# A change to a kernel

A Trainium2 kernel in raw Bass. Each change is traced through the code before it is run; then its result is given, and at the end why.

## The inputs

The reference program's inputs, by name, type and shape:

~~~text
L0_attn_x: float32 [16, 512, 128]
L0_attn_basis: float32 [128, 128]
L0_attn_q_coeffs: float32 [32, 128]
L0_attn_k_coeffs: float32 [32, 128]
L0_attn_v_coeffs: float32 [32, 128]
L0_attn_o_coeffs: float32 [32, 128]
L0_attn_decay_logit: float32 []
L0_attn_out_scale: float32 []
L0_ffn_router_w: float32 [128, 4]
L0_ffn_router_b: float32 [4]
L0_ffn_load_balancer: float32 [4]
L0_ffn_sw_w1: float32 [128, 512]
L0_ffn_sw_w3: float32 [128, 512]
L0_ffn_sw_w2: float32 [512, 128]
L0_ffn_me_eq_w: float32 [128, 128]
L0_ffn_me_eq_b: float32 [128]
L0_ffn_me_wv: float32 [128, 128]
L0_ffn_me_bv: float32 [128]
L0_ffn_me_wo: float32 [128, 128]
L0_ffn_me_bo: float32 [128]
L0_ffn_me_c1w: float32 [128, 256]
L0_ffn_me_c1b: float32 [256]
L0_ffn_me_c2w: float32 [256, 128]
L0_ffn_me_c2b: float32 [128]
L0_ffn_ce_syn_w: float32 [128, 128]
L0_ffn_ce_syn_b: float32 [128]
L0_ffn_ce_wv: float32 [128, 128]
L0_ffn_ce_bv: float32 [128]
L0_ffn_ce_wo: float32 [128, 128]
L0_ffn_ce_bo: float32 [128]
L0_ffn_ce_n1g: float32 [128]
L0_ffn_ce_n1b: float32 [128]
L0_ffn_ce_f1w: float32 [128, 256]
L0_ffn_ce_f1b: float32 [256]
L0_ffn_ce_f2w: float32 [256, 128]
L0_ffn_ce_f2b: float32 [128]
L0_ffn_ce_n2g: float32 [128]
L0_ffn_ce_n2b: float32 [128]
L0_ffn_ce_gen_w: float32 [128, 128]
L0_ffn_ce_gen_b: float32 [128]
L0_ffn_ml_w1: float32 [128, 512]
L0_ffn_ml_b1: float32 [512]
L0_ffn_ml_w2: float32 [512, 128]
L0_ffn_ml_b2: float32 [128]
~~~

## The kernel

This version passes the check below. Parts that the changes do not touch are left out, as marked.

~~~python
from contextlib import ExitStack
import concourse.bass as bass
from concourse import mybir
F32 = mybir.dt.float32
F32R = mybir.dt.float32r
I32 = mybir.dt.int32
ALU = mybir.AluOpType
ACT = mybir.ActivationFunctionType
AX = mybir.AxisListType
P = 128
GROUPS = 16
T = 512
NT = T // P
PAIRS = GROUPS // 2
C = 32
E = 4
I = 512
EPS = 1e-5
DMA_INC = 16
LOADS = [
# ... lines 21 to 28 stand in the diff
_at = 0
for _n, _load in enumerate(LOADS):
    _first = _at
    for _name, _width in _load:
        COL[_name] = (_at, _width)
        LOAD_OF[_name] = _n
# ... lines 35 to 37 left out
VECS = ["me_bv", "me_bo", "me_c1b0", "me_c1b1", "ce_bv", "ce_bo", "n1g", "n1b", "f1b0", "f1b1", "f2b",
        "n2g", "n2b", "ml_b10", "ml_b11", "ml_b12", "ml_b13", "ml_b2"]
ROWS = {"gen_b": (0, P), "router_b": (P, E), "balancer": (P + E, E), "decay_logit": (P + 2 * E, 1),
        "out_scale": (P + 2 * E + 1, 1), "me_c2b": (P + 2 * E + 2, P)}
RCOLS = 2 * (P + E + 1)
SPLIT, _at = {}, 0
for _name, _width in (("w1", I), ("w3", I), ("ml", I), ("f1", 2 * P), ("f2", 2 * P), ("sw2", I),
                      ("ml2", I), ("me", 2 * P), ("qk", 4 * C)):
    SPLIT[_name] = _at
    _at += _width
SCOLS = _at
WEIGHT_SPLITS = [(SPLIT["w1"], "sw_w1", 2 * I), (SPLIT["ml"], "ml_w1", I + 2 * P), (SPLIT["f2"], "f2w", 2 * P),
                 (SPLIT["sw2"], "sw_w2", I), (SPLIT["ml2"], "ml_w2", I)]
# ... lines 51 to 56 left out
assert 2 * NU % BANKS == 0
class Group:
    def __init__(self, pair, off):
        self.pair, self.off = pair, off
        self.par = off % 2
    def next(self):
        return Group(self.pair, self.off + 1)
    def prev(self):
        return Group(self.pair, self.off - 1)
    def count(self, per, n):
        return self.pair * (2 * per) + (self.off * per + n)
    def half(self, per, n):
        return self.pair * per + (self.off // 2 * per + n)
    def index(self):
        return self.pair * 2 + self.off
    def bank(self, unit):
        return (NU * self.off + UNITS.index(unit)) % BANKS
    def uses_before(self, unit):
        return self.pair * (2 * NU // BANKS) + (NU * self.off + UNITS.index(unit)) // BANKS
def two_more(g):
    return not (isinstance(g.pair, int) and g.pair == PAIRS - 1)
def wait(eng, sem, value):
    if not isinstance(value, int) or value > 0:
        eng.wait_ge(sem, value)
def build(nc: bass.Bass, x: bass.AP, weights: bass.AP, vecs: bass.AP, rows: bass.AP, out: bass.AP):
    with ExitStack() as ctx:
        def sb(name, shape, dt=F32):
            return ctx.enter_context(nc.sbuf_tensor(name, shape, dt))
        def sem(name):
            return ctx.enter_context(nc.semaphore(name))
        W = sb("W", [P, WCOLS])
        VEC = sb("VEC", [P, len(VECS)])
        ROW = sb("ROW", [P, RCOLS])
        WH = sb("WH", [P, SCOLS], F32R)
        WL = sb("WL", [P, SCOLS], F32R)
        tokw = sb("tokw", [P, TOKW])
        tokb = sb("tokb", [P, P + E])
        ident = sb("ident", [P, P])
        center = sb("center", [P, P])
        me_b = sb("me_b", [P, 2])
        gen_c = sb("gen_c", [P, P])
        gen_bias = sb("gen_bias", [P, P])
        earlier = sb("earlier", [P, E, E])
# ... lines 100 to 102 left out
        mask = sb("mask", [P, T])
        scaled = sb("scaled", [P, I])
        power = sb("power", [P, 9])
# ... lines 106 to 108 left out
        xT = [sb(f"xT{k}", [P, T]) for k in range(2)]
        xh = [sb(f"xh{k}", [P, T], F32R) for k in range(2)]
        xl = [sb(f"xl{k}", [P, T], F32R) for k in range(2)]
        z = sb("z", [P, NT, P])
        pl = sb("pl", [P, NT, P + E])
        n1 = sb("n1", [P, NT, P])
        Q = sb("Q", [3 * C, T], F32R)
        K = sb("K", [3 * C, T], F32R)
        th = sb("th", [P, NT, T])
        hid = {e: sb(f"hid{e}", [P, k, T]) for e, k in ((0, 4), (3, 4), (1, 2), (2, 2))}
        hidh, hidl = ({e: sb(f"{n}{e}", [P, k, T], F32R) for e, k in ((0, 4), (3, 4), (2, 2))}
                      for n in ("hidh", "hidl"))
        exT = sb("exT", [P, T])
        h2 = sb("h2", [P, T])
        h2h = sb("h2h", [P, T], F32R)
        h2l = sb("h2l", [P, T], F32R)
        u = sb("u", [P, T])
# ... lines 126 to 131 left out
        same = sb("same", [P, NT, E, E])
        rank = sb("rank", [P, NT, E])
        top = sb("top", [P, NT, E])
        topsum = sb("topsum", [P, NT])
        lean = sb("lean", [P, NT, E])
        tlean = sb("tlean", [P, NT, E])
# ... lines 138 to 159 stand in the diff
        ATT = ctx.enter_context(nc.psum_tensor("ATT", [P, NT, P], F32))
        qk_bank = ATT[:, :, :].rearrange("p t n -> p (t n)")
        w_loaded = [sem(f"w_loaded{n}") for n in range(len(LOADS))]
        vec_loaded = sem("vec_loaded")
        row_loaded = sem("row_loaded")
        x_loaded = [sem(f"x_loaded{k}") for k in range(2)]
        out_stored = [sem(f"out_stored{k}") for k in range(2)]
        pool_const = sem("pool_const")
        expo_ready = sem("expo_ready")
        decay_tanh = sem("decay_tanh")
        setup_mm = sem("setup_mm")
        setup_took = sem("setup_took")
        setup_dve = sem("setup_dve")
        split_high = sem("split_high")
# ... lines 174 to 180 stand in the diff
        x_normed = sem("x_normed")
        x_turned = sem("x_turned")
        x_high = sem("x_high")
        x_split = sem("x_split")
        qk_ready = sem("qk_ready")
        qk_high = sem("qk_high")
# ... lines 187 to 189 left out
        c_normed = sem("c_normed")
        c_turned = sem("c_turned")
# ... lines 192 to 214 left out
        def w(name, first=0, width=None):
            at, full = COL[name]
            return W[:, at + first:at + first + (full if width is None else width)]
        def vec(name):
            n = VECS.index(name)
            return VEC[:, n:n + 1]
        def row(name):
            at, width = ROWS[name]
# ... lines 223 to 231 stand in the diff
            turn(Group(0, 1), False, False)
            with eng.Fori(1, PAIRS - 1) as i:
                turn(Group(i, 0), False, False)
                turn(Group(i, 1), False, False)
            turn(Group(PAIRS - 1, 0), False, False)
            turn(Group(PAIRS - 1, 1), False, True)
            tail(Group(PAIRS - 1, 1))
        @block.sync
        def _(sp):
            def load_x(g):
                sp.dma_start(X[g.par][:, :, :], x[g.index()].rearrange("(t p) h -> p t h", p=P)) \
                    .then_inc(x_loaded[g.par], DMA_INC)
            sp.dma_start(ROW[:, :], rows[0:1, :].broadcast_to([P, RCOLS])).then_inc(row_loaded, DMA_INC)
            load_x(Group(0, 0))
            sp.dma_start(VEC[:, :], vecs).then_inc(vec_loaded, DMA_INC)
            for n, (a, b) in enumerate(SPAN):
                sp.dma_start(W[:, a:b], weights[:, a:b]).then_inc(w_loaded[n], DMA_INC)
            load_x(Group(0, 1))
            def store(g):
                sp.wait_ge(out_ready, g.count(1, 1))
                sp.dma_start(out[g.index()].rearrange("(t p) h -> p t h", p=P), OUT[g.par][:, :, :]) \
                    .then_inc(out_stored[g.par], DMA_INC)
            def turn(g, first, last):
                if not first:
                    store(g.prev())
                if two_more(g):
                    sp.wait_ge(att_added, g.count(1, 1))
                    load_x(Group(g.pair, g.off + 2))
            turns(sp, turn, store)
            for k in range(2):
                sp.wait_ge(out_stored[k], DMA_INC * PAIRS)
        @block.gpsimd
        def _(pool):
# ... lines 265 to 269 left out
            pool.iota(expo[:, 0:P], [[-1, P]], base=-1, channel_multiplier=1).then_inc(expo_ready, 1)
            pool.iota(expo[:, P:P + 1], [[0, 1]], base=0, channel_multiplier=1).then_inc(expo_ready, 1)
            pool.iota(expo[:, P + 1:PW], [[-1, P]], base=P - 1, channel_multiplier=0).then_inc(expo_ready, 1)
# ... lines 273 to 275 left out
            const(pool.memset(ident[:, :], 0.0))
            const(pool.affine_select(out=ident[:, :], in_=ident[:, :], compare_op=ALU.not_equal, fill=1.0, base=0,
                                     pattern=[[-1, P]], channel_multiplier=1))
            const(pool.tensor_scalar(center[:, :], ident[:, :], 1.0, -1.0 / P, ALU.mult, ALU.add))
# ... lines 280 to 282 left out
            def root(k):
                pool.tensor_tensor(veps[k][:, :], mv[k][:, :, 1], eps4[:, :], ALU.add)
                pool.drain()
                return pool.tensor_tensor(rstd[k][:, :], veps[k][:, :], nhalf[:, :], ALU.pow)
            def norm(k, src, dst, done):
                root(k)
                pool.tensor_tensor(negmean[k][:, :], mv[k][:, :, 0], minus1[:, :], ALU.mult)
                pool.drain()
                for t in range(NT):
                    pool.tensor_scalar(dst[:, t, :], src[:, t, 0:P], negmean[k][:, t:t + 1], rstd[k][:, t:t + 1],
                                       ALU.add, ALU.mult).then_inc(done, 1)
# ... lines 294 to 296 left out
            norm_x(Group(0, 0))
            for n, (first_col, name, width) in enumerate(WEIGHT_SPLITS):
                pool.wait_ge(split_high, n + 1)
                src = scaled[:, :] if name == "sw_w2" else w(name, 0, width)
                cols = slice(first_col, first_col + width)
                pool.tensor_tensor(WL[:, cols], src, WH[:, cols], ALU.subtract).then_inc(split_low, 1)
            def turn(g, first, last):
                def low(e, a, b):
# ... lines 305 to 307 left out
                    for j in range(a, b):
                        pool.tensor_tensor(hidl[e][:, j, :], hid[e][:, j, :], hidh[e][:, j, :], ALU.subtract) \
                            .then_inc(hid_low[e], 1)
                pool.wait_ge(c_stats, g.count(1, 1))
                norm("c", pl, n1, c_normed)
                if not first:
                    root_u(g.prev())
                if first:
# ... lines 316 to 322 left out
                if two_more(g):
                    norm_x(Group(g.pair, g.off + 2))
# ... lines 325 to 329 left out
        def _(act):
            act.wait_ge(row_loaded, DMA_INC)
            act.activation(power[:, 8:9], row("decay_logit"), ACT.Tanh, scale=0.5).then_inc(decay_tanh, 1)
            def take_x(g):
                act.wait_ge(x_turned, g.count(1, 1))
                act.copy(xT[g.par][:, :], TR[:, :])
                act.copy(xh[g.par][:, :], TR[:, :]).then_inc(x_high, 1)
            def high(n):
                first_col, name, width = WEIGHT_SPLITS[n]
                act.wait_ge(w_loaded[LOAD_OF[name]], DMA_INC)
                src = w(name, 0, width)
                if name == "sw_w2":
                    act.mul(scaled[:, :], src, 0.5).then_inc(half_done, 1)
                    act.wait_ge(half_done, 1)
                    src = scaled[:, :]
                act.copy(WH[:, first_col:first_col + width], src).then_inc(split_high, 1)
            high(0)
# ... lines 347 to 353 stand in the diff
                if bias is None:
                    ins = act.copy(exT[:, :], src)
                else:
                    ins = act.activation(exT[:, :], src, ACT.Identity, bias=vec(bias))
                ins.then_inc(ex_copied, 1)
            def turn(g, first, last):
                def unit(name):
                    act.wait_ge(unit_ready, g.count(NU, UNITS.index(name) + 1))
# ... lines 362 to 372 left out
                act.copy(Q[0:2 * C, :], qk_bank[0:2 * C, :])
                act.copy(Q[2 * C:3 * C, :], qk_bank[0:C, :]).then_inc(qk_high, 1)
                half_gate(0)
                act.copy(K[0:2 * C, :], qk_bank[2 * C:4 * C, :])
                act.copy(K[2 * C:3 * C, :], qk_bank[3 * C:4 * C, :]).then_inc(qk_high, 1)
                for j in range(4):
                    c, free = unit(f"c{j}")
                    act.activation(hid[3][:, j, :], c[:, :], ACT.Gelu, bias=vec(f"ml_b1{j}")).then_inc(free, 1)
                act.wait_ge(c_turned, g.count(1, 1))
                act.activation(h2[:, :], TR[:, :], ACT.Identity, bias=vec("n1b"), scale=vec("n1g")) \
# ... lines 383 to 388 left out
                for j in range(2):
                    f, free = unit(f"f1_{j}")
                    act.activation(hid[2][:, j, :], f[:, :], ACT.Relu, bias=vec(f"f1b{j}")).then_inc(free, 1)
# ... lines 392 to 403 left out
                for j in range(2):
                    m, free = unit(f"m{j}")
                    act.activation(hid[1][:, j, :], m[:, :], ACT.Gelu, bias=me_b[:, j:j + 1]).then_inc(free, 1)
            turns(act, turn, lambda g: None)
        @block.vector
        def _(dve):
            chain = [0]
            def link(ins):
                chain[0] += 1
                ins.then_inc(setup_dve, 1)
                dve.wait_ge(setup_dve, chain[0])
            def x_moments(g):
                dve.wait_ge(x_loaded[g.par], g.half(DMA_INC, DMA_INC))
                for t in range(NT):
                    dve.bn_stats(stats["x"][:, t, :], X[g.par][:, t, :])
                dve.drain()
                for t in range(NT):
                    ins = dve.bn_aggr(mv["x"][:, t, :], stats["x"][:, t, :])
                ins.then_inc(x_stats, 1)
            dve.wait_ge(expo_ready, 3)
# ... lines 424 to 430 stand in the diff
                for _ in range(count):
                    kind, n = DECAY_STEPS[decay_at[0]]
                    if decay_at[0] > 0:
                        dve.wait_ge(decay_step, decay_at[0])
                    if kind == "power" and n == 0:
                        ins = dve.tensor_scalar(power[:, 0:1], power[:, 8:9], 0.5, 0.5, ALU.mult, ALU.add)
                    elif kind == "power":
                        ins = dve.tensor_tensor(power[:, n:n + 1], power[:, n - 1:n], power[:, n - 1:n], ALU.mult)
                    elif kind == "times":
                        ins = dve.tensor_scalar(ptry[:, :], pacc[:, :], power[:, n:n + 1], None, ALU.mult)
                    else:
                        ins = dve.copy_predicated(pacc[:, :], bit[:, n, :], ptry[:, :])
# ... lines 443 to 448 stand in the diff
                dve.wait_ge(setup_mm, taken[0] + 1)
                taken[0] += 1
            def took(ins):
                ins.then_inc(setup_took, 1)
# ... lines 453 to 526 stand in the diff
                    ins = dve.scalar_tensor_tensor(out=OUT[g.par][:, t, :], in0=EX[EX_BANK[e]][:, t, :],
                                                   scalar=coef[g.par][:, t, e:e + 1], in1=OUT[g.par][:, t, :],
                                                   op0=ALU.mult, op1=ALU.add)
                ins.then_inc(ex_taken, 1)
            def expert2_scale(g):
                dve.wait_ge(u_rstd, g.count(1, 1))
                dve.wait_ge(ex_ready, g.count(E, 4))
                for t in range(NT):
                    ins = dve.scalar_tensor_tensor(out=e2[:, t, :], in0=EX[EX_BANK[2]][:, t, :],
                                                   scalar=rstd["u"][:, t:t + 1], in1=gen_bias[:, :],
                                                   op0=ALU.mult, op1=ALU.add)
# ... lines 538 to 541 left out
            def expert2_add(g):
                dve.wait_ge(ex_taken, g.count(E, 4))
                for t in range(NT):
                    ins = dve.scalar_tensor_tensor(out=OUT[g.par][:, t, :], in0=e2[:, t, :],
                                                   scalar=coef[g.par][:, t, 2:3], in1=OUT[g.par][:, t, :],
                                                   op0=ALU.mult, op1=ALU.add)
                ins.then_inc(out_ready, 1)
            def u_moments(g):
                dve.wait_ge(unit_ready, g.count(NU, NU))
# ... lines 551 to 556 stand in the diff
                ins.then_inc(u_stats, 1)
            def expert0(g):
                dve.wait_ge(ex_taken, g.count(E, 1))
                mix(g, 2, 0)
            def turn(g, first, last):
                def unit(name):
                    dve.wait_ge(unit_ready, g.count(NU, UNITS.index(name) + 1))
                    return S[g.bank(name)], released[g.bank(name)]
                if not first:
                    u_moments(g.prev())
                for t in range(NT):
# ... lines 568 to 573 stand in the diff
                    dve.bn_stats(stats["c"][:, t, :], pl[:, t, 0:P])
                dve.drain()
# ... lines 576 to 581 stand in the diff
                        sc, free = unit(f"sc{s}")
                        dve.tensor_tensor(pr[:, s, 0:n], sc[:, 0:n], mask[:, T - n:T], ALU.mult).then_inc(free, 1)
                def silu(j):
                    dve.wait_ge(th_ready, g.count(4, j + 1))
                    a, a_free = S[g.bank(f"a{j}")], released[g.bank(f"a{j}")]
                    dve.scalar_tensor_tensor(out=gate[:, j, :], in0=th[:, j, :], scalar=1.0, in1=a[:, :],
                                             op0=ALU.add, op1=ALU.mult).then_inc(a_free, 1)
                    b, b_free = unit(f"b{j}")
                    dve.wait_ge(a_free, g.uses_before(f"a{j}") + 1)
                    dve.tensor_tensor(hid[0][:, j, :], gate[:, j, :], b[:, :], ALU.mult).then_inc(b_free, 1)
                dve.wait_ge(qk_high, g.count(2, 1))
                dve.tensor_tensor(Q[C:2 * C, :], qk_bank[C:2 * C, :], Q[C:2 * C, :], ALU.subtract)
                silu(0)
# ... lines 595 to 608 stand in the diff
                    ins.then_inc(route_step, 1)
                    dve.wait_ge(route_step, g.count(ROUTE_STEPS, rs[0]))
                logit = pl[:, :, P:P + E]
                mine = logit.unsqueeze(3).broadcast_to([P, NT, E, E])
                other = logit.unsqueeze(2).broadcast_to([P, NT, E, E])
                route(dve.tensor_tensor(same[:, :, :, :], other, mine, ALU.is_equal))
                route(dve.tensor_tensor(same[:, :, :, :], same[:, :, :, :],
                                        earlier[:, :, :].unsqueeze(1).broadcast_to([P, NT, E, E]), ALU.mult))
                route(dve.tensor_tensor(more[:, :, :, :], other, mine, ALU.is_gt))
                route(dve.tensor_tensor(more[:, :, :, :], more[:, :, :, :], same[:, :, :, :], ALU.add))
                route(dve.tensor_reduce(rank[:, :, :], more[:, :, :, :], AX.X, ALU.add))
                route(dve.scalar_tensor_tensor(out=top[:, :, :], in0=rank[:, :, :], scalar=1.5, in1=logit,
                                               op0=ALU.is_lt, op1=ALU.mult))
                route(dve.tensor_reduce(topsum[:, :], top[:, :, :], AX.X, ALU.add))
                dve.scalar_tensor_tensor(out=lean[:, :, :], in0=topsum[:, :].unsqueeze(2).broadcast_to([P, NT, E]),
                                         scalar=-0.5, in1=logit, op0=ALU.mult, op1=ALU.add).then_inc(lean_ready, 1)
                route(dve.tensor_scalar(half[:, :, :], rank[:, :, :], 1.5, 0.5, ALU.is_lt, ALU.mult))
                if not first:
                    expert1(g.prev())
                    expert2_scale(g.prev())
                wait(dve, out_stored[g.par], g.half(DMA_INC, 0))
                dve.wait_ge(att_ready, g.count(1, 1))
                dve.tensor_tensor(OUT[g.par][:, :, :], ATT[:, :, :], X[g.par][:, :, :], ALU.add) \
# ... lines 632 to 634 left out
                route(dve.scalar_tensor_tensor(out=coef[g.par][:, :, :], in0=tlean[:, :, :], scalar=1.0,
                                               in1=half[:, :, :], op0=ALU.add, op1=ALU.mult))
                assert rs[0] == ROUTE_STEPS
                silu(3)
                if not first:
                    expert2_add(g.prev())
                f2, free = unit("f2")
                dve.scalar_tensor_tensor(out=u[:, :], in0=f2[:, :], scalar=vec("f2b"), in1=h2[:, :],
                                         op0=ALU.add, op1=ALU.add).then_inc(free, 1)
                dve.wait_ge(att_added, g.count(1, 1))
                for t in range(NT):
                    ins = dve.scalar_tensor_tensor(out=OUT[g.par][:, t, :], in0=row("me_c2b"),
                                                   scalar=coef[g.par][:, t, 1:2], in1=OUT[g.par][:, t, :],
                                                   op0=ALU.mult, op1=ALU.add)
                ins.then_inc(bias1_added, 1)
                if not last:
                    x_low(g.next())
                dve.wait_ge(bias1_added, g.count(1, 1))
                mix(g, 1, 3)
# ... lines 654 to 661 stand in the diff
            turns(dve, turn, tail)
        @block.tensor
        def _(pe):
# ... lines 665 to 683 stand in the diff
            setup("vo", P, vT[:, :], oT[:, :])
            def turn_x(g):
                for t in range(NT):
                    pe.wait_ge(x_normed, g.count(NT, t + 1))
# ... lines 688 to 713 stand in the diff
                    pe.wait_ge(hid_low[e], g.count(parts, j + 1))
                    wh, wl = WH[:, col + j * P:col + (j + 1) * P], WL[:, col + j * P:col + (j + 1) * P]
                    pe.matmul(bank, wh, hidh[e][:, j, :], start=(j == 0), stop=False)
                    pe.matmul(bank, wh, hidl[e][:, j, :], start=False, stop=False)
                    ins = pe.matmul(bank, wl, hidh[e][:, j, :], start=False, stop=(j == parts - 1))
                ins.then_inc(ex_summed, 1)
            def expert1(g):
# ... lines 721 to 723 left out
                for t in range(NT):
                    for j in range(2):
                        ins = pe.matmul(EX[EX_BANK[1]][:, t, :], hid[1][:, j, t * P:(t + 1) * P],
                                        w("me_c2w", j * P, P), start=(j == 0), stop=(j == 1))
                ins.then_inc(ex_ready, 1)
            def expert2(g):
                pe.wait_ge(ex_taken, g.count(E, 2))
                for t in range(NT):
                    ins = pe.matmul(EX[EX_BANK[2]][:, t, :], u[:, t * P:(t + 1) * P], gen_c[:, :],
                                    start=True, stop=True)
                ins.then_inc(ex_ready, 1)
            def expert_turn(g, n, e):
                pe.wait_ge(ex_copied, g.count(2, n))
                for t in range(NT):
                    ins = pe.transpose(EX[EX_BANK[e]][:, t, :], exT[:, t * P:(t + 1) * P], ident[:, :])
                ins.then_inc(ex_ready, 1)
            def turn(g, first, last):
# ... lines 741 to 743 left out
                def three(name, col, hi, lo):
                    bank = fill(name)
                    wh, wl = WH[:, col:col + P], WL[:, col:col + P]
# ... lines 747 to 754 left out
                        .then_inc(unit_ready, 1)
                wait(pe, att_added, g.count(1, 0))
                wh, wl = (m[:, SPLIT["qk"]:SPLIT["qk"] + 4 * C] for m in (WH, WL))
                pe.matmul(qk_bank, wh, h, start=True, stop=False)
                pe.matmul(qk_bank, wh, l, start=False, stop=False)
                pe.matmul(qk_bank, wl, h, start=False, stop=True).then_inc(qk_ready, 1)
# ... lines 761 to 780 stand in the diff
                three("f1_0", SPLIT["f1"], h2h[:, :], h2l[:, :])
                three("f1_1", SPLIT["f1"] + P, h2h[:, :], h2l[:, :])
                b = g.bank(f"sc{NT - 1}")
                pe.wait_ge(released[b], g.uses_before(f"sc{NT - 1}") + 1)
                for t in range(NT):
                    for s in range(t, NT):
                        ins = pe.matmul(ATT[:, t, :], pr[:, s, t * P:(t + 1) * P], z[:, s, :],
                                        start=(s == t), stop=(s == NT - 1))
                ins.then_inc(att_ready, 1)
                gates(2)
                gates(3)
                if first:
                    pe.wait_ge(split_low, len(WEIGHT_SPLITS))
                else:
                    pe.wait_ge(ex_taken, g.prev().count(E, 3))
                expert_sum(g, 3, 4, SPLIT["ml2"])
                bank = fill("f2")
                for j in range(2):
                    pe.wait_ge(hid_low[2], g.count(2, j + 1))
                    wh, wl = (m[:, SPLIT["f2"] + j * P:SPLIT["f2"] + (j + 1) * P] for m in (WH, WL))
# ... lines 801 to 803 left out
                ins.then_inc(unit_ready, 1)
                pe.wait_ge(h2_ready, g.count(1, 1))
                if not last:
                    turn_x(g.next())
                expert_turn(g, 1, 3)
# ... lines 809 to 814 stand in the diff
                b = g.bank("f2")
                pe.wait_ge(released[b], g.uses_before("f2") + 1)
                bank = fill("ut")
                for t in range(NT):
                    ins = pe.transpose(bank[:, t * P:(t + 1) * P], u[:, t * P:(t + 1) * P], ident[:, :])
                ins.then_inc(unit_ready, 1)
            def tail(g):
                expert1(g)
                expert2(g)
            turns(pe, turn, tail)
ROUTE_STEPS = 9
# ... lines 826 to 832 stand in the diff
    from concourse.bass_utils import run_bass_kernel_spmd
    a = {k[7:] if k.startswith("L0_ffn_") else k: np.asarray(v) for k, v in inputs.items()}
    def chunks(m):
        return np.concatenate([m[j * P:(j + 1) * P] for j in range(m.shape[0] // P)], axis=1)
    basis_t = a["L0_attn_basis"].T
    q, k = a["L0_attn_q_coeffs"].T, a["L0_attn_k_coeffs"].T
    packed = {
        "basisT": basis_t, "qkT": np.concatenate([q, q, k, k], axis=1),
        "vcT": a["L0_attn_v_coeffs"].T, "ocT": a["L0_attn_o_coeffs"].T,
        "ce_x0": np.concatenate([a["ce_syn_w"].T, a["ce_syn_b"][:, None]], axis=1),
        "ce_wv": a["ce_wv"], "ce_wo": a["ce_wo"], "router": a["router_w"], "gen_w": a["ce_gen_w"],
        "sw_w1": a["sw_w1"], "sw_w3": a["sw_w3"],
        "me_x0": np.concatenate([a["me_eq_w"].T, a["me_eq_b"][:, None]], axis=1),
        "me_wv": a["me_wv"], "me_wo": a["me_wo"], "me_c1w": a["me_c1w"],
        "ml_w1": a["ml_w1"], "f1w": a["ce_f1w"],
# ... lines 848 to 852 left out
    vecs = {"me_bv": a["me_bv"], "me_bo": a["me_bo"], "me_c1b0": c1b[0], "me_c1b1": c1b[1],
            "ce_bv": a["ce_bv"], "ce_bo": a["ce_bo"], "n1g": a["ce_n1g"], "n1b": a["ce_n1b"],
            "f1b0": f1b[0], "f1b1": f1b[1], "f2b": a["ce_f2b"], "n2g": a["ce_n2g"], "n2b": a["ce_n2b"],
            "ml_b10": mlb[0], "ml_b11": mlb[1], "ml_b12": mlb[2], "ml_b13": mlb[3],
            "ml_b2": a["ml_b2"]}
    row = np.concatenate([a["ce_gen_b"], a["router_b"], a["load_balancer"],
                          a["L0_attn_decay_logit"].reshape(1), a["L0_attn_out_scale"].reshape(1),
                          a["me_c2b"]])
    arrays = {
        "x": np.ascontiguousarray(a["L0_attn_x"]),
        "weights": np.ascontiguousarray(weights),
        "vecs": np.ascontiguousarray(np.stack([vecs[n] for n in VECS], axis=1)),
        "rows": np.ascontiguousarray(row[None, :]),
    }
    nc = bacc.Bacc("TRN2", target_bir_lowering=False, num_devices=1)
    args = [nc.dram_tensor(n, v.shape, mybir.dt.from_np(v.dtype), kind="ExternalInput").ap()
            for n, v in arrays.items()]
    out = nc.dram_tensor("out", (GROUPS, T, P), F32, kind="ExternalOutput").ap()
# ... lines 871 to 873 left out
~~~

## The check

Each version is built for the chip and then run in the instruction-level simulator with its race detector on. The run must end, and the outputs must be finite and agree with the reference within bounds. A version can fail by a data race, a semaphore race, a deadlock, NaN or inf, wrong values, a read of memory that it has not written, or a refusal by the build. The simulator fills memory that was never written with NaN and refuses most reads of bytes that still belong to an earlier tile.

## Change 1, to the kernel above

~~~diff
--- before.py
+++ after.py
@@ -21,8 +21,8 @@
     [("basisT", P), ("qkT", 4 * C), ("vcT", C), ("ocT", C), ("ce_x0", P + 1), ("ce_wv", P), ("ce_wo", P),
      ("router", E), ("gen_w", P)],
     [("sw_w1", I), ("sw_w3", I)],
+    [("ml_w1", I), ("f1w", 2 * P)],
     [("me_x0", P + 1), ("me_wv", P), ("me_wo", P), ("me_c1w", 2 * P)],
-    [("ml_w1", I), ("f1w", 2 * P)],
     [("f2w", 2 * P), ("sw_w2", I), ("me_c2w", 2 * P), ("ml_w2", I)],
 ]
 COL, LOAD_OF, SPAN = {}, {}, []
@@ -138,22 +138,19 @@
         tlean1 = sb("tlean1", [P, NT, E])
         half = sb("half", [P, NT, E])
         coef = [sb(f"coef{k}", [P, NT, E]) for k in range(2)]
-        def scratch(*shapes):
-            with ExitStack() as lent:
-                return [lent.enter_context(nc.sbuf_tensor(name, [rows_, cols] if isinstance(cols, int) else
-                                                          [rows_, *cols], dt))
-                        for name, rows_, cols, dt in shapes]
+        vT = sb("vT", [C, P])
+        oT = sb("oT", [C, P])
+        ce_x1, ce_x2, me_x1, me_x2 = (sb(name, [P, P + 1]) for name in ("ce_x1", "ce_x2", "me_x1", "me_x2"))
+        gen_s = sb("gen_s", [P, P])
+        bcast = sb("bcast", [P, 2, P])
         PW = 2 * P + 1
-        bit, expo, pacc, ptry = scratch(("bit", P, (7, PW), I32), ("expo", P, PW, I32), ("pacc", P, PW, F32),
-                                        ("ptry", P, PW, F32))
+        with ExitStack() as lent:
+            bit, expo, pacc, ptry = (lent.enter_context(nc.sbuf_tensor(name, shape, dt)) for name, shape, dt in (
+                ("bit", [P, 7, PW], I32), ("expo", [P, PW], I32), ("pacc", [P, PW], F32), ("ptry", [P, PW], F32)))
+        pr = sb("pr", [P, NT, T])
+        e2 = sb("e2", [P, NT, P])
+        sb("rest_of_powers", [P, 10 * PW - 5 * T + 4 * 8])
         gate = sb("gate", [P, 4, T])
-        e2 = sb("e2", [P, NT, P])
-        sb("rest_of_scratch", [P, 10 * PW - 5 * T + 4 * 8])
-        qk_w, vT, oT, ce_x1, ce_x2, me_x1, me_x2, me_w, gen_s, bcast = scratch(
-            ("qk_w", P, 4 * C, F32), ("vT", C, P, F32), ("oT", C, P, F32),
-            ("ce_x1", P, P + 1, F32), ("ce_x2", P, P + 1, F32), ("me_x1", P, P + 1, F32), ("me_x2", P, P + 1, F32),
-            ("me_w", P, 2 * P, F32), ("gen_s", P, P, F32), ("bcast", P, (2, P), F32))
-        pr = sb("pr", [P, NT, T])
         S = [ctx.enter_context(nc.psum_tensor(f"S{b}", [P, T], F32)) for b in range(BANKS)]
         TR = ctx.enter_context(nc.psum_tensor("TR", [P, T], F32))
         EX = [ctx.enter_context(nc.psum_tensor(f"EX{b}", [P, NT, P], F32)) for b in range(2)]
@@ -174,7 +171,6 @@
         half_done = sem("half_done")
         split_low = sem("split_low")
         decay_step = sem("decay_step")
-        setup_done = sem("setup_done")
         unit_ready = sem("unit_ready")
         released = [sem(f"released{b}") for b in range(BANKS)]
         x_stats = sem("x_stats")
@@ -223,9 +219,11 @@
             return ROW[:, at:at + width]
         ALL = [S[0], S[1], S[2], S[3], EX[0], EX[1], ATT]
         flat = [b[:, :] if len(b.shape) == 2 else b[:, :, :].rearrange("p t n -> p (t n)") for b in ALL]
-        MM = ["qk", "vT", "ce1", "oT", "me1", "ce2", "vo", "me2", "ce", "ce_b", "me", "me_b", "gen", "gen_b"]
+        FIRST = ["ce1", "vT", "qk", "oT", "ce2", "vo", "ce", "ce_b"]
+        MM = FIRST + ["me1", "gen", "me2", "gen_b", "me", "me_b"]
+        bank_of = [n % len(ALL) if n < len(FIRST) else ALL.index(EX[n % 2]) for n in range(len(MM))]
         def prod(name, rows_=P, cols=P):
-            return flat[MM.index(name) % len(ALL)][0:rows_, 0:cols]
+            return flat[bank_of[MM.index(name)]][0:rows_, 0:cols]
         block = ctx.enter_context(nc.Block())
         def turns(eng, turn, tail):
             turn(Group(0, 0), True, False)
@@ -347,7 +345,6 @@
             take_x(Group(0, 0))
             for n in range(1, len(WEIGHT_SPLITS)):
                 high(n)
-            act.wait_ge(setup_done, 1)
             def expert_copy(g, n, e, bias):
                 act.wait_ge(ex_summed, g.count(2, n))
                 src = EX[EX_BANK[e]][:, :, :].rearrange("p t n -> p (t n)")
@@ -424,7 +421,6 @@
             dve.memset(pacc[:, :], 1.0)
             for n in range(7):
                 dve.tensor_scalar(bit[:, n, :], expo[:, :], n, 1, ALU.logical_shift_right, ALU.bitwise_and)
-            x_moments(Group(0, 0))
             dve.wait_ge(decay_tanh, 1)
             decay_at = [0]
             def decay_steps(count):
@@ -443,6 +439,8 @@
                     ins.then_inc(decay_step, 1)
                     decay_at[0] += 1
             decay_steps(2)
+            x_moments(Group(0, 0))
+            decay_steps(1)
             taken = [0]
             def product(name):
                 assert MM[taken[0]] == name
@@ -453,74 +451,70 @@
                 dve.wait_ge(setup_took, taken[0])
             dve.wait_ge(vec_loaded, DMA_INC)
             dve.wait_ge(w_loaded[0], DMA_INC)
-            link(dve.tensor_scalar(gen_s[:, :], w("gen_w"), vec("n2g"), None, ALU.mult))
-            link(dve.tensor_copy(bcast[:, 1, :], vec("n2b").broadcast_to([P, P])))
             link(dve.tensor_copy(tokw[:, 2 * P:TOKW], w("router")))
             link(dve.tensor_tensor(tokb[:, P:P + E], row("router_b"), row("balancer"), ALU.add))
-            decay_steps(2)
-            product("qk")
-            took(dve.tensor_copy(qk_w[:, :], prod("qk", cols=4 * C)))
-            decay_steps(2)
-            product("vT")
-            took(dve.tensor_copy(vT[:, :], prod("vT", C)))
-            decay_steps(2)
             product("ce1")
             dve.tensor_scalar(ce_x1[:, P:P + 1], prod("ce1", cols=P + 1)[:, P:P + 1], vec("ce_bv"), None, ALU.add)
             took(dve.tensor_copy(ce_x1[:, 0:P], prod("ce1")))
-            decay_steps(2)
+            product("vT")
+            took(dve.tensor_copy(vT[:, :], prod("vT", C)))
+            product("qk")
+            qk = slice(SPLIT["qk"], SPLIT["qk"] + 4 * C)
+            link(dve.tensor_copy(WH[:, qk], prod("qk", cols=4 * C)))
+            took(dve.tensor_tensor(WL[:, qk], prod("qk", cols=4 * C), WH[:, qk], ALU.subtract))
             product("oT")
             took(dve.tensor_scalar(oT[:, :], prod("oT", C), row("out_scale")[0:C], None, ALU.mult))
-            decay_steps(2)
-            product("me1")
-            dve.tensor_scalar(me_x1[:, P:P + 1], prod("me1", cols=P + 1)[:, P:P + 1], vec("me_bv"), None, ALU.add)
-            took(dve.tensor_copy(me_x1[:, 0:P], prod("me1")))
-            decay_steps(2)
             product("ce2")
             link(dve.tensor_tensor(ce_x2[:, :], prod("ce2", cols=P + 1), w("ce_x0"), ALU.add))
             took(dve.tensor_scalar(ce_x2[:, P:P + 1], ce_x2[:, P:P + 1], vec("ce_bo"), None, ALU.add))
             link(dve.tensor_copy(bcast[:, 0, :], ce_x2[:, P:P + 1].broadcast_to([P, P])))
-            decay_steps(2)
+            assert chain[0] == CE_BIAS_LINK
             product("vo")
             took(dve.tensor_copy(tokw[:, 0:P], prod("vo")))
-            decay_steps(2)
-            product("me2")
-            dve.tensor_scalar(me_x2[:, P:P + 1], prod("me2", cols=P + 1)[:, P:P + 1], vec("me_bo"), None, ALU.add)
-            took(dve.tensor_copy(me_x2[:, 0:P], prod("me2")))
             decay_steps(2)
             product("ce")
             took(dve.tensor_copy(tokw[:, P:2 * P], prod("ce")))
             decay_steps(1)
             product("ce_b")
             took(dve.tensor_copy(tokb[:, 0:P], prod("ce_b")))
-            decay_steps(1)
-            product("me")
-            took(dve.tensor_copy(me_w[:, :], prod("me", cols=2 * P)))
-            decay_steps(1)
-            product("me_b")
-            took(dve.tensor_tensor(me_b[:, :], prod("me_b", cols=2),
-                                   VEC[:, VECS.index("me_c1b0"):VECS.index("me_c1b0") + 2], ALU.add))
-            product("gen")
-            took(dve.tensor_copy(gen_c[:, :], prod("gen")))
-            product("gen_b")
-            took(dve.tensor_tensor(gen_bias[:, :], prod("gen_b"), row("gen_b"), ALU.add))
             def x_low(g):
                 dve.wait_ge(x_high, g.count(1, 1))
                 dve.tensor_tensor(xl[g.par][:, :], TR[:, :], xh[g.par][:, :], ALU.subtract).then_inc(x_split, 1)
-            me, qk = SPLIT["me"], SPLIT["qk"]
-            dve.tensor_copy(WH[:, me:me + 2 * P], me_w[:, :])
-            link(dve.tensor_copy(WH[:, qk:qk + 4 * C], qk_w[:, :]))
             x_low(Group(0, 0))
-            dve.tensor_tensor(WL[:, me:me + 2 * P], me_w[:, :], WH[:, me:me + 2 * P], ALU.subtract)
-            dve.tensor_tensor(WL[:, qk:qk + 4 * C], qk_w[:, :], WH[:, qk:qk + 4 * C], ALU.subtract) \
-                .then_inc(setup_done, 1)
-            assert decay_at[0] == len(DECAY_STEPS)
-            dve.wait_ge(decay_step, len(DECAY_STEPS))
-            dve.tensor_scalar(mask[:, 0:P], pacc[:, P + 1:PW], pacc[:, P:P + 1], power[:, 8:9], ALU.mult, ALU.mult)
-            dve.tensor_scalar(mask[:, P:2 * P], pacc[:, P + 1:PW], pacc[:, P:P + 1], power[:, 7:8],
-                              ALU.mult, ALU.mult)
-            dve.tensor_scalar(mask[:, 2 * P:3 * P], pacc[:, P + 1:PW], pacc[:, P:P + 1], None, ALU.mult)
-            link(dve.tensor_scalar(ptry[:, 0:P], expo[:, 0:P], 0.0, None, ALU.is_ge))
-            link(dve.tensor_tensor(mask[:, 3 * P:T], pacc[:, 0:P], ptry[:, 0:P], ALU.mult))
+            link(dve.tensor_scalar(gen_s[:, :], w("gen_w"), vec("n2g"), None, ALU.mult))
+            link(dve.tensor_copy(bcast[:, 1, :], vec("n2b").broadcast_to([P, P])))
+            assert chain[0] == GEN_LINK
+            def fold_first():
+                dve.wait_ge(w_loaded[LOAD_OF["me_x0"]], DMA_INC)
+                product("me1")
+                dve.tensor_scalar(me_x1[:, P:P + 1], prod("me1", cols=P + 1)[:, P:P + 1], vec("me_bv"), None, ALU.add)
+                took(dve.tensor_copy(me_x1[:, 0:P], prod("me1")))
+                product("gen")
+                took(dve.tensor_copy(gen_c[:, :], prod("gen")))
+            def fold_second():
+                product("me2")
+                dve.tensor_scalar(me_x2[:, P:P + 1], prod("me2", cols=P + 1)[:, P:P + 1], vec("me_bo"), None, ALU.add)
+                took(dve.tensor_copy(me_x2[:, 0:P], prod("me2")))
+                product("gen_b")
+                took(dve.tensor_tensor(gen_bias[:, :], prod("gen_b"), row("gen_b"), ALU.add))
+            def fold_last():
+                me = slice(SPLIT["me"], SPLIT["me"] + 2 * P)
+                product("me")
+                link(dve.tensor_copy(WH[:, me], prod("me", cols=2 * P)))
+                took(dve.tensor_tensor(WL[:, me], prod("me", cols=2 * P), WH[:, me], ALU.subtract))
+                product("me_b")
+                took(dve.tensor_tensor(me_b[:, :], prod("me_b", cols=2),
+                                       VEC[:, VECS.index("me_c1b0"):VECS.index("me_c1b0") + 2], ALU.add))
+            def finish_mask():
+                decay_steps(len(DECAY_STEPS) - decay_at[0])
+                dve.wait_ge(decay_step, len(DECAY_STEPS))
+                dve.tensor_scalar(mask[:, 0:P], pacc[:, P + 1:PW], pacc[:, P:P + 1], power[:, 8:9],
+                                  ALU.mult, ALU.mult)
+                dve.tensor_scalar(mask[:, P:2 * P], pacc[:, P + 1:PW], pacc[:, P:P + 1], power[:, 7:8],
+                                  ALU.mult, ALU.mult)
+                dve.tensor_scalar(mask[:, 2 * P:3 * P], pacc[:, P + 1:PW], pacc[:, P:P + 1], None, ALU.mult)
+                link(dve.tensor_scalar(ptry[:, 0:P], expo[:, 0:P], 0.0, None, ALU.is_ge))
+                link(dve.tensor_tensor(mask[:, 3 * P:T], pacc[:, 0:P], ptry[:, 0:P], ALU.mult))
             def mix(g, n, e):
                 dve.wait_ge(ex_ready, g.count(E, n))
                 for t in range(NT):
@@ -551,6 +545,7 @@
                 for t in range(NT):
                     ins = dve.bn_stats(stats["u"][:, t, :], S[g.bank("ut")][:, t * P:(t + 1) * P])
                 ins.then_inc(released[g.bank("ut")], 1)
+            def u_combine(g):
                 dve.drain()
                 for t in range(NT):
                     ins = dve.bn_aggr(mv["u"][:, t, :], stats["u"][:, t, :])
@@ -568,6 +563,8 @@
                     dve.wait_ge(z_taken, g.count(NT, t + 1))
                     dve.tensor_tensor(pl[:, t, :], S[g.bank(f"tok{t}")][:, P:TOKW], tokb[:, :], ALU.add) \
                         .then_inc(released[g.bank(f"tok{t}")], 1)
+                    if first:
+                        decay_steps(2)
                 for t in range(NT):
                     b = g.bank(f"tok{t}")
                     dve.wait_ge(released[b], g.uses_before(f"tok{t}") + 1)
@@ -576,6 +573,8 @@
                 for t in range(NT):
                     ins = dve.bn_aggr(mv["c"][:, t, :], stats["c"][:, t, :])
                 ins.then_inc(c_stats, 1)
+                if first:
+                    fold_first()
                 def masked_scores():
                     for s in range(NT):
                         n = (s + 1) * P
@@ -595,14 +594,20 @@
                 dve.wait_ge(qk_high, g.count(2, 2))
                 dve.tensor_tensor(K[2 * C:3 * C, :], qk_bank[3 * C:4 * C, :], K[2 * C:3 * C, :], ALU.subtract) \
                     .then_inc(qk_split, 1)
+                if first:
+                    fold_second()
+                    finish_mask()
                 masked_scores()
                 if first:
                     x_moments(g.next())
                 else:
                     expert0(g.prev())
+                    u_combine(g.prev())
                 dve.wait_ge(h2_high, g.count(1, 1))
                 dve.tensor_tensor(h2l[:, :], h2[:, :], h2h[:, :], ALU.subtract).then_inc(h2_low, 1)
                 silu(1)
+                if first:
+                    fold_last()
                 rs = [0]
                 def route(ins):
                     rs[0] += 1
@@ -654,8 +659,9 @@
                 if two_more(g):
                     x_moments(Group(g.pair, g.off + 2))
             def tail(g):
+                expert0(g)
                 u_moments(g)
-                expert0(g)
+                u_combine(g)
                 expert1(g)
                 expert2_scale(g)
                 expert2_add(g)
@@ -665,19 +671,18 @@
             done = [0]
             def setup(name, n_out, lhsT, rhs, rows_=P):
                 assert MM[done[0]] == name
-                if done[0] >= len(ALL):
-                    pe.wait_ge(setup_took, done[0] - len(ALL) + 1)
+                before = [n for n in range(done[0]) if bank_of[n] == bank_of[done[0]]]
+                if before:
+                    pe.wait_ge(setup_took, before[-1] + 1)
                 pe.matmul(prod(name, rows_, n_out), lhsT, rhs, start=True, stop=True).then_inc(setup_mm, 1)
                 done[0] += 1
             def after(name):
                 pe.wait_ge(setup_took, MM.index(name) + 1)
             pe.wait_ge(w_loaded[0], DMA_INC)
+            setup("ce1", P + 1, w("ce_wv"), w("ce_x0"))
+            setup("vT", P, w("vcT"), w("basisT"), C)
             setup("qk", 4 * C, w("basisT"), w("qkT"))
-            setup("vT", P, w("vcT"), w("basisT"), C)
-            setup("ce1", P + 1, w("ce_wv"), w("ce_x0"))
             setup("oT", P, w("ocT"), w("basisT"), C)
-            pe.wait_ge(w_loaded[2], DMA_INC)
-            setup("me1", P + 1, w("me_wv"), w("me_x0"))
             after("ce1")
             setup("ce2", P + 1, w("ce_wo"), ce_x1[:, :])
             after("oT")
@@ -688,26 +693,29 @@
                     ins = pe.transpose(TR[:, t * P:(t + 1) * P], xn[:, t, :], ident[:, :])
                 ins.then_inc(x_turned, 1)
             pe.wait_ge(pool_const, POOL_CONSTS)
-            turn_x(Group(0, 0))
-            after("me1")
-            setup("me2", P + 1, w("me_wo"), me_x1[:, :])
             after("ce2")
             setup("ce", P, ce_x2[:, 0:P], ident[:, :])
             pe.wait_ge(setup_dve, CE_BIAS_LINK)
             setup("ce_b", P, bcast[:, 0, :], ident[:, :])
-            after("me2")
-            setup("me", 2 * P, me_x2[:, 0:P], w("me_c1w"))
-            pe.wait_ge(setup_took, MM.index("me_b") - len(ALL) + 1)
-            for j in range(2):
-                ins = pe.matmul(flat[MM.index("me_b") % len(ALL)][:, j:j + 1], w("me_c1w", j * P, P),
-                                me_x2[:, P:P + 1], start=True, stop=True)
-            ins.then_inc(setup_mm, 1)
-            done[0] += 1
-            setup("gen", P, center[:, :], gen_s[:, :])
-            setup("gen_b", P, bcast[:, 1, :], w("gen_w"))
-            after("gen_b")
-            pe.wait_ge(setup_done, 1)
-            pe.wait_ge(split_low, 2)
+            turn_x(Group(0, 0))
+            def fold_first():
+                pe.wait_ge(w_loaded[LOAD_OF["me_x0"]], DMA_INC)
+                setup("me1", P + 1, w("me_wv"), w("me_x0"))
+                pe.wait_ge(setup_dve, GEN_LINK)
+                setup("gen", P, center[:, :], gen_s[:, :])
+            def fold_second():
+                after("me1")
+                setup("me2", P + 1, w("me_wo"), me_x1[:, :])
+                setup("gen_b", P, bcast[:, 1, :], w("gen_w"))
+            def fold_last():
+                after("me2")
+                setup("me", 2 * P, me_x2[:, 0:P], w("me_c1w"))
+                pe.wait_ge(setup_took, MM.index("gen_b") + 1)
+                for j in range(2):
+                    ins = pe.matmul(flat[bank_of[MM.index("me_b")]][:, j:j + 1], w("me_c1w", j * P, P),
+                                    me_x2[:, P:P + 1], start=True, stop=True)
+                ins.then_inc(setup_mm, 1)
+            after("ce_b")
             def expert_sum(g, e, parts, col):
                 bank = EX[EX_BANK[e]][:, :, :].rearrange("p t n -> p (t n)")
                 for j in range(parts):
@@ -761,20 +769,29 @@
                 def gates(j):
                     three(f"a{j}", SPLIT["w1"] + j * P, h, l)
                     three(f"b{j}", SPLIT["w3"] + j * P, h, l)
+                if first:
+                    fold_first()
+                    pe.wait_ge(split_low, 1)
                 gates(0)
+                if first:
+                    fold_second()
+                    pe.wait_ge(split_low, 2)
                 for j in range(4):
                     three(f"c{j}", SPLIT["ml"] + j * P, h, l)
                 pe.wait_ge(qk_split, g.count(1, 1))
                 for s in range(NT):
+                    if s == NT - 1:
+                        for t in range(NT):
+                            pe.wait_ge(c_normed, g.count(NT, t + 1))
+                            ins = pe.transpose(TR[:, t * P:(t + 1) * P], n1[:, t, :], ident[:, :])
+                        ins.then_inc(c_turned, 1)
                     bank = fill(f"sc{s}")
                     pe.matmul(bank[:, 0:(s + 1) * P], K[:, s * P:(s + 1) * P], Q[:, 0:(s + 1) * P],
                               start=True, stop=True).then_inc(unit_ready, 1)
-                for t in range(NT):
-                    pe.wait_ge(c_normed, g.count(NT, t + 1))
-                    ins = pe.transpose(TR[:, t * P:(t + 1) * P], n1[:, t, :], ident[:, :])
-                ins.then_inc(c_turned, 1)
                 gates(1)
-                if not first:
+                if first:
+                    fold_last()
+                else:
                     expert1(g.prev())
                     expert2(g.prev())
                 pe.wait_ge(h2_low, g.count(1, 1))
@@ -809,6 +826,8 @@
                 if not first:
                     pe.wait_ge(ex_taken, g.prev().count(E, 4))
                 expert_sum(g, 0, 4, SPLIT["sw2"])
+                if first:
+                    pe.wait_ge(setup_took, len(MM))
                 three("m0", SPLIT["me"], h, l)
                 three("m1", SPLIT["me"] + P, h, l)
                 expert_turn(g, 2, 0)
@@ -826,7 +845,8 @@
 DECAY_STEPS = ([("power", 0), ("power", 1), ("times", 0), ("power", 2), ("take", 0)]
                + [s for n in range(1, 7) for s in (("power", n + 2), ("times", n), ("take", n))])
 POOL_CONSTS = 10
-CE_BIAS_LINK = 6
+CE_BIAS_LINK = 5
+GEN_LINK = 7
 def kernel(**inputs):
     import numpy as np
     import concourse.bacc as bacc
~~~

### Trace

1. The hunks, in order.
 - LOADS: the `ml_w1`/`f1w` load becomes index 2, and the `me_*` load becomes index 3.
 - Buffers: `scratch` goes. `vT`, `oT`, `ce_x1`..`me_x2`, `gen_s`, `bcast` become own tensors. `bit, expo, pacc, ptry` are lent, then overlaid by `pr`, `e2`, `rest_of_powers`. `gate` is separate.
 - Semaphore `setup_done` removed, with its ACT wait and PE wait.
 - `MM` reordered; `bank_of` added, sending later products to EX[0]/EX[1].
 - DVE setup: new order, `qk` split directly out of PSUM, folds moved into the first turn.
 - `u_moments` split into `u_moments` and `u_combine`; tail reordered.
 - PE setup: folds moved into the first turn; the `c_turned` transpose moved before `sc3`.
 - Constants: `CE_BIAS_LINK` 5, `GEN_LINK` 7.

2. Load order. `w` reads through `COL`, and waits use `LOAD_OF` in `high(n)`. `LOAD_OF["me_x0"]` is 3, used by both folds. The old `w_loaded[2]` wait is gone. `me_c2w` is in load 4; `expert1` runs for g=0 only in turn 1, after `high(4)` led to `split_low` 5. This closes.

3. Space of the overlay. The lent four take 7·PW + 3·PW = 10·PW words, PW = 257, so 2570 words = 10280 bytes. `pr` takes 4·512 = 2048 words and `e2` 512, together 2560 = 5T. The remainder is 10·257 − 2560 + 32 = 42 words, so the filler covers the rest with 32 words for padding. `gate` follows beyond. Inside: `bit` words 0..1798, `expo` 1799..2055, `pacc` 2056..2312, `ptry` 2313..2569. `pr` covers `bit` and most of `expo`, with padding shifting this a little. `e2` covers `pacc` and `ptry`.

4. Space growth. Formerly the second scratch (128+128+128+4·129+256+128+256 = 1540 words) was shared with `pr`. Now vT, oT, four x, gen_s, bcast = 128+128+516+128+256 = 1156 words, 4.6 KB, are added. The total cannot be formed from the printed lines, since `TOKW`, `WCOLS` and several tensors are partly omitted. A rough sum: W is 128+128+32+32+129+128+128+4+128 = 837, plus 1024, 768, 641, and 512+512+256+512 = 1792, in all 5062 words. WH and WL have SCOLS = 512·5+256·3+128 = 3456 each, 6912. xT, xh, xl 6·512 = 3072. z, n1 1024, pl 528, Q, K 1024, th 2048. hid 12·512 = 6144; hidh and hidl 20·512 = 10240. exT, h2, h2h, h2l, u 2560. mask and scaled 1024. X, OUT 4·512 = 2048. pr, e2 2602, gate 2048. Small ones about 2500. The sum is near 49,000 words, 196 KB, against 208 KiB (53,248 words). Adding 1156 leaves room.

5. Who still reads lent bytes when `pr` is written? `masked_scores` writes `pr` on DVE after `finish_mask`. `finish_mask` takes the last `decay_steps`, waits `decay_step` at `len(DECAY_STEPS)`, and ends with `link`. The last link waits its own increment; three unlinked mask writes read `pacc` before it. `pr` word range 0..2047 overlays `bit` and `expo`; the last `expo` reader is the linked `ptry` compare, waited. `bit`'s last reader is the `take` step, waited. `e2` is written in turn 1 by `expert2_scale`, long after `pacc` reads on the same queue with waits between. `mask` writes at 0:3P are read by `masked_scores`: sc0 uses mask[:, 384:512], linked. sc1 uses [256:512], whose third write precedes two linked operations on DVE; in-order completion behind waited later instructions covers it. Closes.

6. Does step counting fit? `DECAY_STEPS` has 5+18 = 23. Taken: 2, 1, 2, 1, then 2 in each of 4 tok iterations = 8, total 14, so `finish_mask` takes 9. No overrun.

7. Link counts. tokw router 1, tokb 2, `qk` high 3, ce2 4, bcast0 5: `CE_BIAS_LINK` 5 is asserted. gen_s 6, bcast1 7: `GEN_LINK` 7. Lines 424 to 430 of the old file include the pacc memset and bit, not linked as printed. If any linked there, the old total would disagree: old links gen_s, bcast1, tokw, tokb, ce2, bcast0 = 6, the old constant. Fits.

8. Product order and banks. MM indexes: ce1 0, vT 1, qk 2, oT 3, ce2 4, vo 5, ce 6, ce_b 7, me1 8, gen 9, me2 10, gen_b 11, me 12, me_b 13. Banks: 0..6 then ce_b to S0; me1 8 to EX[0], gen 9 to EX[1], me2 EX[0], gen_b EX[1], me EX[0], me_b EX[1]. ALL: S0,S1,S2,S3,EX0,EX1,ATT. ce2 (4) is in EX0, vo EX1, ce ATT.
 PE order: ce1, vT, qk, oT, ce2, vo, ce, ce_b, matching. `before` for ce_b is [0], wait 1. me1: before [4], wait 5. gen: before [5], wait 6. me2: before [4, 8], wait 9. gen_b wait 10. me wait 11. me_b: explicit wait index gen_b+1 = 12. `done` is not advanced after it, harmless.

9. `took` increments `setup_took` on the DVE instruction itself and PE waits for that count, so DVE's own writes are complete before PE passes. For `qk`: WH link, then WL `took`. ce1's first write is before `took` on the same queue; same for me1. The subtract WL reads WH after link. Product order on DVE: ce1, vT, qk, oT, ce2, vo, ce, ce_b, then me1, gen, me2, gen_b, me, me_b. Matches.

10. PSUM reuse by the turn. `after("ce_b")` makes PE wait 8 takes before its first turn; products 0..7 are all read by then, so S banks and ATT (ce) are free. `qk_bank` = ATT. EX0/EX1 host folds until 14 takes. Which first-turn matmul writes EX? `expert_sum(g, 3, ...)` comes after `f2`'s predecessors; `fold_last` precedes it on PE, but PE waits `setup_took` 14 only before `m0`. So `expert_sum(g,3)` writes EX[EX_BANK[3]] with me or me_b perhaps unread? In the first turn it waits `split_low` 5 and `hid_low`. Its gating: `gates(1)`, fold_last, `h2_low`, f1, ATT, then `gates(2)`, `gates(3)`. `pe.wait_ge(released[b]...)` for sc3 is earlier. DVE `fold_last` sits after `silu(1)`; `gates(3)` fills need banks released by later DVE work. Is there a line ordering expert_sum(3) after `me_b`'s take?

11. Test that. BANKS: TR, EX 2, ATT take 4 of 8, so BANKS = 4. UNITS includes tok0-3, a/b 8, c 4, sc 4, f1 2, f2, m 2, ut, NU = 26; 2·26 % 4 = 0 holds. In fill order: tok0-3, a0,b0, c0-3, sc0-3, a1,b1, f1_0,f1_1, a2,b2,a3,b3, f2. b3 follows a2 by three and f1_1 by four, a1 by eight. a2 sits four after a1: its fill waits a1's release (silu(1), before fold_last). b2 waits b1's release. a3 waits f1_0, b3 waits f1_1, both ACT. So the gates need only `silu(1)`. ATT matmul waits sc3's release, before silu(1).

12. So EX[EX_BANK[3]] is guarded by `hid_low[3]`, from Pool after hid[3]; hid[3] comes from c0..c3 Gelu, early. Pool's `low` calls stand in omitted lines. Fold_last on DVE follows silu(1): waits me, two operations, then me_b. On PE between `fold_last` and `expert_sum`: `h2_low` (already before), f1 six matmuls, ATT ten matmuls, gates(2), (3) twelve matmuls of 512 columns. Does anything in that span wait for a DVE instruction after fold_last? b1's release is silu(1)'s last. `att_ready` is PE's own. No printed wait.

13. `hid_low[3]` and `split_low` come from Pool. Pool could wait something later in DVE, for instance through `norm_x(Group(0, 1))`. In the first turn `norm_x(g+1)` needs `x_stats` from `x_moments(g.next())`, before silu(1). `hid_low[3]` with `low(3, ...)` lies in the left-out lines, and ACT's `hid_high`. The ACT take of `x` for next and `lean_ready`/`tlean` also: ACT may do `tlean` (waits `lean_ready`, which DVE issues after fold_last) before the hidh copies for expert 3, but those lines are left out. The reverse direction also matters: `me_b` is read by ACT only for m0/m1, after the 14 wait.

14. `f1_0`/`f1_1` releases come through ACT Relu, and a3 and b3 wait them. ACT's order is printed: c gelus, h2, then lines 383 to 388 left out, then f1 Relu. A `half_gate(1)` tanh there waits a1 only. Tanh of `lean` waiting `lean_ready` probably lies at 392 to 403, after Relu. If it precedes the hidh[3] copies, expert_sum is ordered; the printed lines do not show it.

15. Remaining places. The transpose before `sc3` writes TR: TR's earlier readers `x_low` and `take_x` precede `qk_split`, as DVE x_low precedes turn. It waits `c_normed`, needing `c_stats`, ahead of `fold_first` on DVE; no cycle. `fold_second` on DVE waits me2 and gen_b, issued by PE after gates(0): b0 fill waits tok1's release, early. sc0 needs c releases by ACT, whose Gelu is independent. fold_last on PE follows gates(1): a1 waits sc0's release, reached after finish_mask; silu(1) then runs before fold_last. No deadlock. `u_combine` after expert0 drains first; `u_stats` later feeds Pool `root_u` after `norm c`, which waits nothing of it; PE `expert2` needs only ex_taken. Tail: expert0 before u_moments, ut and ex_ready independent. WH `me` write: Pool's splits and ACT's `WH` copies take other columns.

16. Weighing. The EX reuse by `expert_sum(3)` against `me`/`me_b` is the riskiest access; DVE's reads wait only on two PE products issued some thirty matmuls earlier, and the closing line would be a wait behind `hid_low[3]` in left-out lines. `me_b` is a full explicit wait before `m0`, suggesting the author relied on another chain for EX. No certain fault appears elsewhere, so the forecast leans to a pass, with a data race on EX as the alternative.

Verdict before the run: it passes the check (chance of passing: 60 in 100).

### Result

The version failed with a data race.

~~~text
PsumBankConflict: PSUM bank conflict (core 0): PE WRITE(EX0) and the earlier DVE READ(EX0) both use PSUM bank 5, partitions 0-31, and nothing orders them: the earlier instruction is DVE instruction #100 and engine PE is only synchronized with DVE instructions through #98.
Prior Instruction I-1122 : DVE TensorTensor wait:S[setup_dve]>=10 out=[dt.float32r@WL_set+3072:[[3456, 128], [1, 256]]] in=[dt.float32@EX0_set:[[512, 128], [1, 256]], dt.float32r@WH_set+3072:[[3456, 128], [1, 256]]] op=AluOpType.subtract  update:S[setup_took]++1
Current Instruction I-2165 :  PE Matmult wait:S[hid_low3]>=1 out=[dt.float32@EX0_set:[[512, 128], [1, 512]]] in=[dt.float32r@hidh3_set:[[2048, 128], [1, 512]], dt.float32r@WH_set+2560:[[3456, 128], [1, 128]]] start_tensor_calc=True stop_tensor_calc=False tile_size=(128, 128) tile_position=(0, 0) 
~~~

## Trying a fix

Step 10 found it: DVE's `me` subtract (WL+3072, #100) still reads EX0 when `expert_sum(g, 3, ...)` (WH+2560, `hid_low3`) writes it, PE knowing DVE only through #98. The 14-take wait must precede both expert sums, so that the `me_b` bank is covered too.

~~~diff
--- before.py
+++ after.py
@@ -809,4 +809,5 @@
                 if first:
                     pe.wait_ge(split_low, len(WEIGHT_SPLITS))
+                    pe.wait_ge(setup_took, len(MM))
                 else:
                     pe.wait_ge(ex_taken, g.prev().count(E, 3))
@@ -827,6 +828,4 @@
                     pe.wait_ge(ex_taken, g.prev().count(E, 4))
                 expert_sum(g, 0, 4, SPLIT["sw2"])
-                if first:
-                    pe.wait_ge(setup_took, len(MM))
                 three("m0", SPLIT["me"], h, l)
                 three("m1", SPLIT["me"] + P, h, l)
~~~

All 14 takes then finish before either expert sum writes an EX bank, and `m0` stays behind the same wait. No cycle shows: DVE reaches the takes after `silu(1)`, whose units and all fold products PE issues earlier. The wait adds no count or space. The remaining risk is a second fault that this early stop hid, such as one in the lent buffers or the reordered tail. Chance of passing: 86 in 100.

The patched version passed the check.

The run confirms that the moved wait cures the fault; the patched version was not run on a chip. "still reads EX0 when" overstates the message, which reports missing order and shows no overlap in time. EX0 alone needs the thirteenth take. The fourteenth covers the last setup read of EX1; that `expert_sum(g, 0, ...)` writes that bank rests on the left-out `EX_BANK`. "must precede both expert sums" is too strong. By step 11's fill order, the fill of `f2` ahead of `expert_sum(g, 0, ...)` already waits for the release of `a2` by `silu(2)`, which comes after `fold_last` on DVE. That too rests on left-out lines: `fill`, `UNITS` and the call of `silu(2)`. Given up is only the chance to overlap `expert_sum(g, 3, ...)` with the fourteenth take, since an overlap with the thirteenth is the fault itself. In the patched version no other printed place shows the slip.

## Why change 1 failed

The rule is that a matmul may start a new group in a PSUM bank only after a wait that covers, directly or through a chain of waits, the last read of it by another engine in the same quadrant. Before the change `after("gen_b")`, the fourteenth take, stood ahead of every turn. The Trainium skill's PSUM page adds that a TensorE write and a VectorE read meeting in one bank and quadrant raise `PSUM_COLLISION` and mostly corrupt the read, so a run on a chip can go wrong.

The trace in hindsight. Step 16 went wrong. Steps 10 to 12 had already named the pair and said "No printed wait", yet step 16 assumed "the closing line would be a wait behind `hid_low[3]`" and forecast a pass. Step 14's guess about a `lean` tanh ahead of the copies served the same hope. Printed code pointed the other way: `hid[3]` comes from the `c` Gelus, while DVE's `fold_last` sits after `silu(1)`.

Step 16 also read an explicit wait before `m0` as a sign of another chain, and counted the distance in matmuls; 28 matmuls lie between, and distance orders nothing. The patched version supplies the wait that steps 10 to 12 had looked for.

Step 4 miscounted the last load: 256+512+256+512 is 1536, not 1792, so W is 4806 words, not 5062. Its space finding stands. Step 3 has `e2` cover all of `ptry`, but `e2` ends at word 2559 and `ptry` runs to at least word 2569, so the filler takes its end; this too changes nothing. Step 10's remark that the `gates(3)` fills need later DVE work was false, as step 11 found. In step 11's own fill order `b3` follows `a1` by seven, not eight, which changes nothing there.

To carry over. When setup products move into a main loop's first turn and share PSUM banks with its work, find for each bank's first loop write a wait that covers the last setup read. A wait placed before a later use of the products does not guard the bank.
